# Pool-engine row gathers in the edge and dense stages: block announcements moved into the next block's issue, with paced DMA issue

A Trainium2 kernel in raw Bass, reviewed for correctness before it was run.

## The reference

~~~python
import numpy as np
import jax
import jax.numpy as jnp
def _softmax(x, axis=-1):
    return jax.nn.softmax(x, axis=axis)
def _gelu(x):
    return jax.nn.gelu(x, approximate=True)
def _silu(x):
    return jax.nn.silu(x)
def _sigmoid(x):
    return jax.nn.sigmoid(x)
def _layernorm(x, axis=-1, eps=1e-05):
    m = jnp.mean(x, axis=axis, keepdims=True)
    v = jnp.var(x, axis=axis, keepdims=True)
    return (x - m) / jnp.sqrt(v + eps)
def _scatter_add(tgt, idx, src, axis=0):
    return tgt.at[idx].add(src)
def _segment_sum(src, seg, n):
    return jax.ops.segment_sum(src, seg, n)
kernel_name = 'mk_gnn_preln_d2_gnn_r8_247c67'
def setup_inputs(seed: int=0):
    np.random.seed(seed)
    _w = jnp.asarray
    def _rec_inputs():
        import jax
        import jax.numpy as jnp
        _gk = jax.random.key(seed)
        x = -0.000202 + 1 * jax.random.normal(jax.random.fold_in(_gk, 1), (12500, 128), jnp.float32)
        src = jax.random.randint(jax.random.fold_in(_gk, 2), (200000,), 0, 12500, jnp.int32)
        dst = jnp.minimum((12500 * jax.random.uniform(jax.random.fold_in(_gk, 3), (200000,)) ** 2.0).astype(jnp.int32), 99999)
        _o = jnp.argsort(dst, stable=True)
        src = src[_o]
        dst = dst[_o]
        edge_attr_16 = 0.000254156 + 0.999948 * jax.random.normal(jax.random.fold_in(_gk, 12), (200000, 16), jnp.float32)
        return (x, src, dst, edge_attr_16)
    x, src, dst, edge_attr_16 = _rec_inputs()
    def _L0_gnn_setup():
        import jax, jax.numpy as jnp
        import numpy as np
        N_NODES = 6250
        N_EDGES = 100000
        D = 128
        key = jax.random.key(seed)
        k1, k2, k3, k4, k5 = jax.random.split(key, 5)
        N = jax.random.normal(k1, (N_NODES, D), dtype=jnp.float32)
        W1 = jax.random.normal(k2, (D, D), dtype=jnp.float32) * (1.0 / np.sqrt(D))
        w2 = jax.random.normal(k3, (D,), dtype=jnp.float32) * (1.0 / np.sqrt(D))
        src = jax.random.randint(k4, (N_EDGES,), 0, N_NODES, dtype=jnp.int32)
        dst = jax.random.randint(k5, (N_EDGES,), 0, N_NODES, dtype=jnp.int32)
        return {'N': N, 'W1': W1, 'w2': w2, 'src': src, 'dst': dst}
    _L0_gnn_all = _L0_gnn_setup()
    _L0_gnn_in = {k: v for k, v in _L0_gnn_all.items() if k in ('W1', 'w2')}
    del _L0_gnn_all
    def _L1_gnn_setup():
        import jax, jax.numpy as jnp
        import numpy as np
        N_NODES = 6250
        N_EDGES = 100000
        IN_CH = 128
        HIDDEN = 16
        HEADS = 8
        OUT_CH = 128
        EDGE_DIM = 16
        def _lin_params(key, fan_in, fan_out, bias=True):
            k1, k2 = jax.random.split(key)
            s = 1.0 / np.sqrt(fan_in)
            W = jax.random.uniform(k1, (fan_in, fan_out), jnp.float32, -s, s)
            if bias:
                b = jax.random.uniform(k2, (fan_out,), jnp.float32, -s, s)
                return (W, b)
            return W
        def transformer_conv(x, src, dst, edge_attr, Wq, bq, Wk, bk, Wv, bv, We, Ws, bs, heads, concat):
            N = x.shape[0]
            E = src.shape[0]
            C = Wq.shape[1] // heads
            q = (x @ Wq + bq).reshape(N, heads, C)
            k = (x @ Wk + bk).reshape(N, heads, C)
            v = (x @ Wv + bv).reshape(N, heads, C)
            e = (edge_attr @ We).reshape(E, heads, C)
            key_e = k[src] + e
            alpha = jnp.sum(q[dst] * key_e, axis=-1) / jnp.sqrt(jnp.asarray(C, x.dtype))
            m = jax.ops.segment_max(alpha, dst, num_segments=N)
            p = jnp.exp(alpha - m[dst])
            denom = jax.ops.segment_sum(p, dst, num_segments=N)
            w = p / (denom[dst] + 1e-16)
            msg = (v[src] + e) * w[..., None]
            agg = jax.ops.segment_sum(msg.reshape(E, heads * C), dst, num_segments=N).reshape(N, heads, C)
            out = agg.reshape(N, heads * C) if concat else agg.mean(axis=1)
            return out + (x @ Ws + bs)
        key = jax.random.key(seed)
        ks = jax.random.split(key, 16)
        x = jax.random.normal(ks[0], (N_NODES, IN_CH), jnp.float32)
        edge_index = jax.random.randint(ks[1], (2, N_EDGES), 0, N_NODES, jnp.int64)
        edge_attr = jax.random.normal(ks[2], (N_EDGES, EDGE_DIM), jnp.float32)
        HC0 = HEADS * HIDDEN
        Wq0, bq0 = _lin_params(ks[3], IN_CH, HC0)
        Wk0, bk0 = _lin_params(ks[4], IN_CH, HC0)
        Wv0, bv0 = _lin_params(ks[5], IN_CH, HC0)
        We0 = _lin_params(ks[6], EDGE_DIM, HC0, bias=False)
        Ws0, bs0 = _lin_params(ks[7], IN_CH, HC0)
        Wq1, bq1 = _lin_params(ks[8], HC0, OUT_CH)
        Wk1, bk1 = _lin_params(ks[9], HC0, OUT_CH)
        Wv1, bv1 = _lin_params(ks[10], HC0, OUT_CH)
        We1 = _lin_params(ks[11], EDGE_DIM, OUT_CH, bias=False)
        Ws1, bs1 = _lin_params(ks[12], HC0, OUT_CH)
        return dict(x=x, edge_index=edge_index, edge_attr=edge_attr, Wq0=Wq0, bq0=bq0, Wk0=Wk0, bk0=bk0, Wv0=Wv0, bv0=bv0, We0=We0, Ws0=Ws0, bs0=bs0, Wq1=Wq1, bq1=bq1, Wk1=Wk1, bk1=bk1, Wv1=Wv1, bv1=bv1, We1=We1, Ws1=Ws1, bs1=bs1)
    _L1_gnn_all = _L1_gnn_setup()
    _L1_gnn_in = {k: v for k, v in _L1_gnn_all.items() if k in ('Wq0', 'bq0', 'Wk0', 'bk0', 'Wv0', 'bv0', 'We0', 'Ws0', 'bs0', 'Wq1', 'bq1', 'Wk1', 'bk1', 'Wv1', 'bv1', 'We1', 'Ws1', 'bs1')}
    del _L1_gnn_all
    return {'x': x, 'src': src, 'dst': dst, 'edge_attr_16': edge_attr_16, 'L0_gnn_W1': _L0_gnn_in['W1'], 'L0_gnn_w2': _L0_gnn_in['w2'], 'L1_gnn_Wq0': _L1_gnn_in['Wq0'], 'L1_gnn_bq0': _L1_gnn_in['bq0'], 'L1_gnn_Wk0': _L1_gnn_in['Wk0'], 'L1_gnn_bk0': _L1_gnn_in['bk0'], 'L1_gnn_Wv0': _L1_gnn_in['Wv0'], 'L1_gnn_bv0': _L1_gnn_in['bv0'], 'L1_gnn_We0': _L1_gnn_in['We0'], 'L1_gnn_Ws0': _L1_gnn_in['Ws0'], 'L1_gnn_bs0': _L1_gnn_in['bs0'], 'L1_gnn_Wq1': _L1_gnn_in['Wq1'], 'L1_gnn_bq1': _L1_gnn_in['bq1'], 'L1_gnn_Wk1': _L1_gnn_in['Wk1'], 'L1_gnn_bk1': _L1_gnn_in['bk1'], 'L1_gnn_Wv1': _L1_gnn_in['Wv1'], 'L1_gnn_bv1': _L1_gnn_in['bv1'], 'L1_gnn_We1': _L1_gnn_in['We1'], 'L1_gnn_Ws1': _L1_gnn_in['Ws1'], 'L1_gnn_bs1': _L1_gnn_in['bs1']}
def reference(x, src, dst, edge_attr_16, L0_gnn_W1, L0_gnn_w2, L1_gnn_Wq0, L1_gnn_bq0, L1_gnn_Wk0, L1_gnn_bk0, L1_gnn_Wv0, L1_gnn_bv0, L1_gnn_We0, L1_gnn_Ws0, L1_gnn_bs0, L1_gnn_Wq1, L1_gnn_bq1, L1_gnn_Wk1, L1_gnn_bk1, L1_gnn_Wv1, L1_gnn_bv1, L1_gnn_We1, L1_gnn_Ws1, L1_gnn_bs1):
    import jax
    import jax.numpy as jnp
    def _L0_gnn_ref(N, W1, w2, src, dst):
        import jax, jax.numpy as jnp
        import numpy as np
        N_NODES = 6250
        N_EDGES = 100000
        D = 128
        n_nodes = N.shape[0]
        logit = jnp.tanh(N @ W1.T) @ w2
        e = logit[src]
        seg_max = jax.ops.segment_max(e, dst, num_segments=n_nodes)
        seg_max = jnp.where(jnp.isfinite(seg_max), seg_max, 0.0)
        ex = jnp.exp(e - seg_max[dst])
        denom = jax.ops.segment_sum(ex, dst, num_segments=n_nodes)
        a = ex / denom[dst]
        Np = jax.ops.segment_sum(a[:, None] * N[src], dst, num_segments=n_nodes)
        return Np
    def _L1_gnn_ref(x, edge_index, edge_attr, Wq0, bq0, Wk0, bk0, Wv0, bv0, We0, Ws0, bs0, Wq1, bq1, Wk1, bk1, Wv1, bv1, We1, Ws1, bs1):
        import jax, jax.numpy as jnp
        import numpy as np
        N_NODES = 6250
        N_EDGES = 100000
        IN_CH = 128
        HIDDEN = 16
        HEADS = 8
        OUT_CH = 128
        EDGE_DIM = 16
        def _lin_params(key, fan_in, fan_out, bias=True):
            k1, k2 = jax.random.split(key)
            s = 1.0 / np.sqrt(fan_in)
            W = jax.random.uniform(k1, (fan_in, fan_out), jnp.float32, -s, s)
            if bias:
                b = jax.random.uniform(k2, (fan_out,), jnp.float32, -s, s)
                return (W, b)
            return W
        def transformer_conv(x, src, dst, edge_attr, Wq, bq, Wk, bk, Wv, bv, We, Ws, bs, heads, concat):
            N = x.shape[0]
            E = src.shape[0]
            C = Wq.shape[1] // heads
            q = (x @ Wq + bq).reshape(N, heads, C)
            k = (x @ Wk + bk).reshape(N, heads, C)
            v = (x @ Wv + bv).reshape(N, heads, C)
            e = (edge_attr @ We).reshape(E, heads, C)
            key_e = k[src] + e
            alpha = jnp.sum(q[dst] * key_e, axis=-1) / jnp.sqrt(jnp.asarray(C, x.dtype))
            m = jax.ops.segment_max(alpha, dst, num_segments=N)
            p = jnp.exp(alpha - m[dst])
            denom = jax.ops.segment_sum(p, dst, num_segments=N)
            w = p / (denom[dst] + 1e-16)
            msg = (v[src] + e) * w[..., None]
            agg = jax.ops.segment_sum(msg.reshape(E, heads * C), dst, num_segments=N).reshape(N, heads, C)
            out = agg.reshape(N, heads * C) if concat else agg.mean(axis=1)
            return out + (x @ Ws + bs)
        src, dst = (edge_index[0], edge_index[1])
        h = transformer_conv(x, src, dst, edge_attr, Wq0, bq0, Wk0, bk0, Wv0, bv0, We0, Ws0, bs0, heads=HEADS, concat=True)
        h = jax.nn.relu(h)
        out = transformer_conv(h, src, dst, edge_attr, Wq1, bq1, Wk1, bk1, Wv1, bv1, We1, Ws1, bs1, heads=1, concat=False)
        return out
    edge_index = jnp.stack([src, dst])
    h = jnp.maximum(_layernorm(x, axis=-1), 0.0)
    x = x + _L0_gnn_ref(h, L0_gnn_W1, L0_gnn_w2, src, dst)
    h = jnp.maximum(_layernorm(x, axis=-1), 0.0)
    x = x + _L1_gnn_ref(h, edge_index, edge_attr_16, L1_gnn_Wq0, L1_gnn_bq0, L1_gnn_Wk0, L1_gnn_bk0, L1_gnn_Wv0, L1_gnn_bv0, L1_gnn_We0, L1_gnn_Ws0, L1_gnn_bs0, L1_gnn_Wq1, L1_gnn_bq1, L1_gnn_Wk1, L1_gnn_bk1, L1_gnn_Wv1, L1_gnn_bv1, L1_gnn_We1, L1_gnn_Ws1, L1_gnn_bs1)
    return x
_drawn_inputs = setup_inputs
def setup_inputs(seed=0):
    import zlib
    import numpy as np
    out = dict(_drawn_inputs(seed))
    spreads = {}
    factors = {'L1_gnn_bq0': 8.0,
     'L1_gnn_Wk0': 5.486,
     'L1_gnn_bk0': 8.0,
     'L1_gnn_Wq1': 2.832,
     'L1_gnn_bq1': 8.0,
     'L1_gnn_Wk1': 8.0,
     'L1_gnn_bk1': 8.0}
    for name, (base, spread) in spreads.items():
        noise = np.random.default_rng([zlib.crc32(name.encode()), seed]).standard_normal(out[name].shape)
        drawn = base * np.exp(spread * noise) if base else spread * noise
        out[name] = jnp.asarray(drawn.astype(out[name].dtype))
    for name, factor in factors.items():
        out[name] = (out[name] * factor).astype(out[name].dtype)
    return out
~~~

## The kernel before

This version passed the check below.

Parts that the change does not touch are left out, as marked.

~~~python
from contextlib import ExitStack
import concourse.bass as bass
from concourse import mybir
F32 = mybir.dt.float32
I32 = mybir.dt.int32
U32 = mybir.dt.uint32
U16 = mybir.dt.uint16
BF16 = mybir.dt.bfloat16
ALU = mybir.AluOpType
ACT = mybir.ActivationFunctionType
AX = mybir.AxisListType
ds = bass.ds
P = 128
N_NODES = 12500
N_EDGES = 200000
D = 128
HEADS = 8
HEAD_DIM = D // HEADS
EDGE_DIM = 16
NODE_TILES = -(-N_NODES // P)
NODES = NODE_TILES * P
SLOTS = NODE_TILES + 1
J = 4
BLOCKS = -(-N_EDGES // (J * P))
EDGES = BLOCKS * J * P
CHUNKS = -(-BLOCKS * J // P)
EDGE_TILES = CHUNKS * P
ITEMS = BLOCKS + NODE_TILES - 1
U = 8
PACK = 4
GROUPS = ITEMS // PACK
QB = 4
PAD_DST = NODES - 1
ROWS_B = 7
BATCHES = NODE_TILES // ROWS_B
TAIL = EDGE_DIM + 1
ACC_W = D + TAIL
HW = HEAD_DIM + 1
BIG = 2.0 ** 100
FAR = 2.0 ** 99
EDGES_B = J * P
LN_EPS = 1e-5
DEN_EPS = 1e-16
assert ITEMS % U == 0 and NODE_TILES % ROWS_B == 0 and BATCHES % 2 == 0
def rolled(eng, total, unroll, lag, step, begin=None, peel=2):
    assert lag <= unroll
# ... lines 47 to 58 left out
    for n in range(rounds * unroll, total + lag):
        if begin and n % unroll == 0:
            begin(n // unroll)
        step(n, n % unroll)
def settle(g, eng):
    eng.sem_inc(g.settled, 1)
def has(n, total):
    return not isinstance(n, int) or 0 <= n < total
class Signal:
    def __init__(self, sem):
        self.sem, self.base = sem, 0
    def wait(self, eng, n):
        if isinstance(n, int) and self.base + n + 1 <= 0:
            return
        eng.wait_ge(self.sem, n + (self.base + 1))
# ... lines 74 to 94 left out
def sb(g, stack, name, shape, dt=F32):
    return stack.enter_context(g.nc.sbuf_tensor(name, shape, dt))
def pb(g, stack, name, shape):
    return stack.enter_context(g.nc.psum_tensor(name, shape, F32))
def sem(g, name):
    return g.ctx.enter_context(g.nc.semaphore(name))
def buffers(g):
    def scratch(name, shape):
        return g.nc.dram_tensor(name, shape, F32, kind="Internal").ap()
# ... lines 104 to 111 left out
    g.parts = {D: g.nc.dram_tensor("query_parts", [SLOTS * P, 3 * D], BF16, kind="Internal").ap()}
# ... lines 113 to 119 left out
    g.item_words = sb(g, ctx, "item_words", [1, GROUPS], I32)
    g.block_ends = sb(g, ctx, "block_ends", [1, 392], I32)
    g.ident_b = sb(g, ctx, "ident_b", [P, P], BF16)
    g.iota_b = sb(g, ctx, "iota_b", [P, P], BF16)
# ... lines 124 to 127 left out
def prepare(g):
    nc, t = g.nc, g.t
    ident, tile_base, neg_big, ln_eps = g.ident, g.tile_base, g.neg_big, g.ln_eps
    dst_cols, last_cols, src_cols = g.dst_cols, g.last_cols, g.src_cols
    item_words, block_ends, resets, row_scratch = g.item_words, g.block_ends, g.resets, g.row_scratch
    g.settled = sem(g, "settled")
    s_const = sem(g, "const_ready")
# ... lines 135 to 138 left out
    with ExitStack() as ph:
# ... lines 140 to 208 left out
        def _(dve):
# ... lines 210 to 248 left out
            v.memset(jump[0:1, BLOCKS:392], 0.0).then_inc(s_dve, 1)
            v.tensor_copy(block_ends[:], end[:]).then_inc(s_dve, 1)
            dve.wait_ge(s_const, 11)
            v.tensor_copy(g.iota_b[:], iota_ni[:])
# ... lines 253 to 326 left out
def hidden_stage(g):
# ... lines 328 to 330 left out
    V, S_, T_ = nc.vector, nc.scalar, nc.tensor
# ... lines 332 to 446 left out
class Items:
    def __init__(self, g, eng, lag=U):
        self.g, self.eng, self.lag = g, eng, lag
    def begin(self, r):
        self.known, self.words = {}, {}
        for w in range((U - self.lag) // PACK, 2 * U // PACK):
            at = r * (U // PACK) + (w - U // PACK)
            if not isinstance(at, int) or 0 <= at < GROUPS:
                self.words[w] = self.eng.value_load(self.g.item_words[0:1, ds(at, 1)])
    def _unpacked(self, k, tile):
        if (k, tile) not in self.known:
            word = self.words[k // PACK]
            if k % PACK == 0:
                value = (word >> 9) & 127 if tile else word & 511
            else:
                value = self._unpacked(k - 1, tile) + ((word >> (14 + 2 * (k % PACK) + tile)) & 1)
            self.known[k, tile] = self.g.nc.s_assert_within(
                self.eng.snap(value), 0, NODE_TILES if tile else BLOCKS - 1,
                skip_runtime_bounds_check_because="the item list was clamped to it on the chip")
        return self.known[k, tile]
    def block(self, u, lag=0):
        return self._unpacked(U + u - lag, 0)
    def tile(self, u, lag=0):
        return self._unpacked(U + u - lag, 1)
EDGE_SIGNALS = ("rel", "onehot", "kv", "prod", "alpha", "scan", "ends", "shown", "peak", "fresh_max",
                "drop", "kept_max", "gap", "message", "scaled", "summed",
                "onehotT", "query", "attrT", "edge", "alphaT", "prefix", "tile_max", "edge_max",
                "partial",
                "onehotT_sb", "attrT_sb", "onehot32", "rows", "absent", "factor", "weight")
def edge_signals(g):
    g.edge = {k: Signal(sem(g, "edge_" + k)) for k in EDGE_SIGNALS}
    g.block_words_loaded = [sem(g, f"block_words_loaded{k}") for k in range(U)]
    g.attrs_loaded = [sem(g, f"attrs_loaded{k}") for k in range(U)]
    g.query_loaded = [sem(g, f"query_loaded{k}") for k in range(QB)]
    g.resets_base = g.attrs_base = g.query_base = 0
    g.gathered = [sem(g, f"gathered{k}") for k in range(8)]
    g.gathered_base = [0] * 8
    g.blocks_ready, g.blocks_base = sem(g, "blocks_ready"), 0
def blocks_gathered(g, ring_blocks):
    g.blocks_base += BLOCKS
    for k in range(ring_blocks):
        g.gathered_base[k] += len(range(k, BLOCKS, ring_blocks)) * 16 * J
def edge_stage(g, kind, rows, width, heads, ring_blocks):
    nc, t = g.nc, g.t
    V, S_, T_ = nc.vector, nc.scalar, nc.tensor
    E, H, R = g.edge, heads, ring_blocks
    pool_k, multi, single = kind == "pool", kind == "multi", kind == "single"
    acc_w = {"pool": D + 1, "multi": H * HW, "single": ACC_W}[kind]
    query_w = ACC_W if single else D
    gathered, blocks_ready, blocks_base = g.gathered, g.blocks_ready, g.blocks_base
    gathered_base = list(g.gathered_base)
    ring_read = E["kv" if multi else "rows"]
    resets_base, attrs_base, query_base = g.resets_base, g.attrs_base, g.query_base
    with ExitStack() as ph:
        ring = sb(g, ph, f"ring_{kind}", [P, R, J, width])
        rel = sb(g, ph, f"rel_{kind}", [P, U, J])
        onehot = sb(g, ph, f"onehot_{kind}", [P, U, J, P], BF16)
        onehotT = sb(g, ph, f"onehotT_{kind}", [P, U, J, P], BF16)
        reset = sb(g, ph, f"reset_{kind}", [J * H, U, P])
        prefix = sb(g, ph, f"prefix_{kind}", [J * H, 2, P])
        ends = sb(g, ph, f"ends_{kind}", [P, 2, J, H + 1], BF16)
        absent = sb(g, ph, f"absent_{kind}", [P, 2, J])
        shown = sb(g, ph, f"shown_{kind}", [P, 2, J, H])
        peak = sb(g, ph, f"peak_{kind}", [P, 2, H])
        fresh = sb(g, ph, f"fresh_{kind}", [P, 2, H], BF16)
        drop = sb(g, ph, f"drop_{kind}", [P, 2, H])
        factor = sb(g, ph, f"factor_{kind}", [P, 4, H])
        gap = sb(g, ph, f"gap_{kind}", [P, 2, J, H])
        if multi:
            kv = sb(g, ph, "kv", [P, 4, J, 2, D])
            prod = sb(g, ph, "prod_multi", [P, J, D])
            onehot32 = sb(g, ph, "onehot32", [P, 2, J, P])
            message = sb(g, ph, "message_multi", [P, 2, J, H, HW])
            attr = sb(g, ph, "attr_multi", [P, U, J, EDGE_DIM])
            attrT = sb(g, ph, "attrT", [J * EDGE_DIM, 2, P])
            w_edge = sb(g, ph, "w_edge", [J * EDGE_DIM, J, D])
        else:
            weight = sb(g, ph, f"weight_{kind}", [P, 2, J])
            message = sb(g, ph, f"message_{kind}", [P, 2, J, P])
            row = sb(g, ph, f"row_{kind}", [P, U, J, ACC_W if single else width])
        if single:
            prod = sb(g, ph, "prod_single", [P, J, ACC_W])
        if not pool_k:
            alpha = sb(g, ph, f"alpha_{kind}", [P, U, J * H])
            query = sb(g, ph, f"query_{kind}", [P, QB, 3, query_w], BF16)
        ps_s = pb(g, ph, f"ps_s_{kind}", [P, J * P])
        ps_q = pb(g, ph, f"ps_q_{kind}", [P, J, D])
        ps_e = pb(g, ph, f"ps_e_{kind}", [P, 512])
        ps_a = pb(g, ph, f"ps_a_{kind}", [P, 512])
        ps_f = pb(g, ph, f"ps_f_{kind}", [P, 512])
        ps_m = pb(g, ph, f"ps_m_{kind}", [P, 512])
        ps_x = pb(g, ph, f"ps_x_{kind}", [P, 512])
        ps_p = pb(g, ph, f"ps_p_{kind}", [P, 512])
        turned = ps_s[:, 0:J * P // 2].bitcast(BF16).rearrange("p (j n) -> p j n", j=J)
        tile_max = ps_m[:, 0:J * (H + 1)].rearrange("p (j h) -> p j h", j=J)
        edge_max = ps_x[:, 0:J * H].rearrange("p (j h) -> p j h", j=J)
        tail_q = ps_e[:, 0:J * TAIL].rearrange("p (j c) -> p j c", j=J)
        block = ph.enter_context(nc.Block())
        def logits(u):
            return row[:, u, :, D + 1] if pool_k else alpha[:, u]
        def in_ring(items, u, lag, a, b):
            slot = ds(items.block(u, lag) & (R - 1), 1)
            return ring[:, slot, :, a:b].rearrange("p r j w -> p (r j) w")
        @block.gpsimd
        def _(pool):
            items_done = None
            for n in range(BLOCKS):
                u = n % R
                if n >= R:
                    pool.wait_ge(ring_read.sem, items_done + ring_read.base)
                    settle(g, pool)
                for j in range(J):
                    c = n * J + j
                    pool.indirect_dma_start(
                        out=ring[:, u, j, :], out_offset=None, in_=rows,
                        in_offset=bass.IndirectOffsetOnAxis(ap=g.src_cols[:, c:c + 1], axis=0),
                    ).then_inc(gathered[u], 16)
                if R <= n + 1 < BLOCKS:
                    items_done = pool.value_load(g.block_ends[0:1, n + 1 - R:n + 2 - R], min_val=1, max_val=ITEMS)
                pool.wait_ge(gathered[u], gathered_base[u] + (n // R + 1) * 16 * J)
                pool.sem_inc(blocks_ready, 1)
        @block.sync
        def _(sp):
            if multi:
                sp.wait_ge(g.w_edge_clear, 1)
                for j in range(J):
                    sp.dma_start(w_edge[j * EDGE_DIM:(j + 1) * EDGE_DIM, j, :], t["L1_gnn_We0"])\
                      .then_inc(g.w_edge_loaded, 16)
            items = Items(g, sp, 0)
            def step(n, u):
                b = items.block(u)
                E["scan"].wait(sp, n - U)
                settle(g, sp)
                src = g.resets[ds(b * J, J), :]
                if H > 1:
                    src = src.unsqueeze(1).to_broadcast([J, H, P])
                sp.dma_start(reset[:, u], src).then_inc(g.block_words_loaded[u], 16)
                if not pool_k:
                    E["query"].wait(sp, n - QB)
                    settle(g, sp)
                    sp.dma_start(query[:, u % QB].rearrange("p a c -> p (a c)"),
                                 g.parts[query_w].rearrange("(t p) c -> p t c", p=P)[:, ds(items.tile(u), 1), :]
                                 .rearrange("p t c -> p (t c)")).then_inc(g.query_loaded[u % QB], 16)
                    E["attrT" if multi else "partial"].wait(sp, n - U)
                    settle(g, sp)
                    sp.dma_start(attr[:, u] if multi else row[:, u, :, D:D + EDGE_DIM],
                                 t["edge_attr_16"].rearrange("(k p) c -> p k c", p=P)[:, ds(b * J, J), :])\
                      .then_inc(g.attrs_loaded[u], 16)
            rolled(sp, ITEMS, U, 0, step, items.begin, peel=ITEMS // U)
        def loaded(eng, sems, base, n, u):
            per = 16 // len(sems)
            eng.wait_ge(sems[u % len(sems)], n * per + (16 - (u % len(sems)) * per + base))
        @block.vector
        def _(dve):
            items = Items(g, dve, 5)
            if multi:
                V.memset(w_edge[:], 0.0).then_inc(g.w_edge_clear, 1)
            if single:
                V.memset(row[:, :, :, ACC_W - 1:ACC_W], 1.0)
            V.memset(g.run_max[:], -BIG)
            V.memset(g.acc[:], 0.0).then_inc(g.acc_clear, 1)
            dve.wait_ge(g.acc_clear, 1 + ("pool", "multi", "single").index(kind))
            def step(n, u):
                m1, u1 = n - 1, (u - 1) % U
                m2, u2, p2 = n - 2, (u - 2) % U, u % 2
                m3, u3, p3 = n - 3, (u - 3) % U, (u - 3) % 2
                m4, u4, p4 = n - 4, (u - 4) % U, u % 2
                m5, f5 = n - 5, (u - 5) % 4
                if has(n, ITEMS):
                    V.tensor_scalar(rel[:, u], g.dst_cols[:, ds(items.block(u) * J, J)],
                                    g.tile_base[:, ds(items.tile(u), 1)], None, ALU.subtract)\
                     .then_inc(E["rel"].sem, 1)
                if has(m5, ITEMS):
                    a5 = g.acc[:, ds(items.tile(u, 5), 1), 0:acc_w]
                if multi and has(m5, ITEMS):
                    E["factor"].wait(dve, m5)
                    E["summed"].wait(dve, m5 - 1)
                    a5h = a5.rearrange("p t (h c) -> p (t h) c", h=H)
                    V.tensor_tensor(out=a5h, in0=a5h, in1=factor[:, f5].unsqueeze(2).to_broadcast([P, H, HW]),
                                    op=ALU.mult).then_inc(E["scaled"].sem, 1)
                if has(m3, ITEMS):
                    E["tile_max"].wait(dve, m3)
                    E["absent"].wait(dve, m3)
                    V.tensor_tensor(out=shown[:, p3], in0=tile_max[:, :, 0:H],
                                    in1=absent[:, p3].unsqueeze(2).to_broadcast([P, J, H]), op=ALU.add)\
                     .then_inc(E["shown"].sem, 1)
                if has(m2, ITEMS):
                    E["alphaT"].wait(dve, m2)
                    E["prefix"].wait(dve, m2 - 2)
                    loaded(dve, g.block_words_loaded, resets_base, m2, u2)
                    V.tensor_tensor_scan(prefix[:, p2], reset[:, u2], ps_a[0:J * H, 0:P], -BIG, ALU.add, ALU.max)\
                     .then_inc(E["scan"].sem, 1)
                if has(n, ITEMS):
                    E["rel"].wait(dve, n)
                    E["partial"].wait(dve, n - U)
                    for j in range(J):
                        i = V.tensor_scalar(onehot[:, u, j], g.iota_b[:], rel[:, u, j:j + 1], None, ALU.is_equal)
                    i.then_inc(E["onehot"].sem, 1)
                if has(m3, ITEMS):
                    E["shown"].wait(dve, m3)
                    V.tensor_reduce(peak[:, p3], shown[:, p3].rearrange("p j h -> p h j"), AX.X, ALU.max)\
                     .then_inc(E["peak"].sem, 1)
                if multi and has(m1, ITEMS):
                    E["edge"].wait(dve, m1)
                    E["message"].wait(dve, m1 - 4)
                    dve.wait_ge(blocks_ready, items.block(u, 1) + (1 + blocks_base))
                    V.tensor_tensor(out=kv[:, u1 % 4],
                                    in0=in_ring(items, u, 1, 0, 2 * D).rearrange("p j (a c) -> p j a c", a=2),
                                    in1=ps_e[:].rearrange("p (j c) -> p j c", j=J).unsqueeze(2)
                                    .to_broadcast([P, J, 2, D]), op=ALU.add).then_inc(E["kv"].sem, 1)
                if has(m3, ITEMS):
                    kept = g.run_max[:, ds(items.tile(u, 3), 1), 0:H].rearrange("p t h -> p (t h)")
                    E["peak"].wait(dve, m3)
                    E["kept_max"].wait(dve, m3 - 1)
                    E["edge_max"].wait(dve, m3 - 2)
                    V.tensor_tensor(out=fresh[:, p3], in0=peak[:, p3], in1=kept, op=ALU.max)\
                     .then_inc(E["fresh_max"].sem, 1)
                if has(m4, ITEMS):
                    E["weight"].wait(dve, m4)
                    E["partial"].wait(dve, m4 - 2)
                    if multi:
# ... lines 668 to 681 left out
                if has(m5, ITEMS):
# ... lines 683 to 692 left out
                    i.then_inc(E["summed"].sem, 1)
                if has(m1, ITEMS) and not pool_k:
                    E["query"].wait(dve, m1)
                    E["alpha"].wait(dve, m1 - 1)
# ... lines 697 to 706 left out
                if has(m2, ITEMS):
# ... lines 708 to 711 left out
                    V.tensor_tensor(out=ends[:, p2, :, 0:H],
                                    in0=ps_f[:, 0:J * H].rearrange("p (j h) -> p j h", j=J),
                                    in1=last.to_broadcast([P, J, H]), op=ALU.mult).then_inc(E["ends"].sem, 1)
                if has(m1, ITEMS) and not pool_k:
                    E["prod"].wait(dve, m1)
                    V.tensor_reduce(alpha[:, u1], prod[:].rearrange("p j (h c) -> p (j h) c", h=H), AX.X, ALU.add)\
# ... lines 718 to 728 left out
        def _(pe):
            if multi:
                pe.wait_ge(g.w_edge_loaded, 16 * J)
            def step(n, u):
                m2, u2, p2 = n - 2, (u - 2) % U, u % 2
                m3, u3, p3 = n - 3, (u - 3) % U, (u - 3) % 2
                m5, u5, p5 = n - 5, (u - 5) % U, (u - 5) % 2
                if multi and has(n, ITEMS):
                    loaded(pe, g.attrs_loaded, attrs_base, n, u)
                    E["onehotT_sb"].wait(pe, n - 1)
# ... lines 739 to 765 left out
                if has(m2, ITEMS):
# ... lines 767 to 769 left out
                    T_.transpose(ps_f[:, 0:J * H], prefix[:, p2], g.ident[0:J * H, 0:J * H])\
                      .then_inc(E["prefix"].sem, 1)
                if multi and has(n, ITEMS):
                    E["attrT_sb"].wait(pe, n)
                    E["kv"].wait(pe, n - 1)
# ... lines 775 to 783 left out
                if has(m2, ITEMS):
# ... lines 785 to 789 left out
                    i.then_inc(E["tile_max"].sem, 1)
                if not pool_k and has(n, ITEMS):
                    loaded(pe, g.query_loaded, query_base, n, u)
                    E["onehotT_sb"].wait(pe, n)
# ... lines 794 to 797 left out
                                          start=(k == 0), stop=(k == 2))
                        for k in range(3 if single else 0):
                            i = T_.matmul(tail_q[:, j], onehotT[:, u, j], query[:, u % QB, k, D:ACC_W],
                                          start=(k == 0), stop=(k == 2))
                    i.then_inc(E["query"].sem, 1)
            rolled(pe, ITEMS, U, 5, step, peel=ITEMS // U)
        @block.scalar
        def _(act):
            items = Items(g, act, 0)
            copied = D if single else width
            def step(n, u):
                m2, p2 = n - 2, u % 2
                m3, u3, p3, f3 = n - 3, (u - 3) % U, (u - 3) % 2, (u - 3) % 4
                if multi and has(n, ITEMS):
                    E["attrT"].wait(act, n)
                    E["edge"].wait(act, n - 2)
                    S_.activation(attrT[:, u % 2], ps_s[0:J * EDGE_DIM, 0:P], ACT.Copy)\
                      .then_inc(E["attrT_sb"].sem, 1)
                if has(n, ITEMS):
                    E["onehotT"].wait(act, n)
                    E["edge_max"].wait(act, n - U)
                    S_.activation(onehotT[:, u], turned, ACT.Copy).then_inc(E["onehotT_sb"].sem, 1)
                if multi and has(m3, ITEMS):
                    E["partial"].wait(act, m3 - 2)
                    S_.activation(onehot32[:, p3], onehot[:, u3], ACT.Copy).then_inc(E["onehot32"].sem, 1)
                if has(m2, ITEMS):
                    E["tile_max"].wait(act, m2)
                    E["shown"].wait(act, m2 - 2)
                    S_.activation(absent[:, p2], tile_max[:, :, H], ACT.Identity, bias=g.neg_big[:])\
                      .then_inc(E["absent"].sem, 1)
                if not multi and has(n, ITEMS):
                    E["partial"].wait(act, n - U)
                    act.wait_ge(blocks_ready, items.block(u) + (1 + blocks_base))
                    settle(g, act)
                    S_.activation(row[:, u, :, 0:copied], in_ring(items, u, 0, 0, copied), ACT.Copy)\
                      .then_inc(E["rows"].sem, 1)
                if has(m3, ITEMS):
                    E["drop"].wait(act, m3)
                    E["summed"].wait(act, m3 - 4)
                    S_.activation(factor[:, f3], drop[:, p3], ACT.Exp).then_inc(E["factor"].sem, 1)
                    E["gap"].wait(act, m3)
                    if multi:
                        E["partial"].wait(act, m3 - 2)
                        i = S_.activation(message[:, p3, :, :, HEAD_DIM:HW].rearrange("p j h c -> p j (h c)"),
                                          gap[:, p3], ACT.Exp)
                    else:
                        E["message"].wait(act, m3 - 2)
                        i = S_.activation(weight[:, p3].unsqueeze(2), gap[:, p3], ACT.Exp)
                    i.then_inc(E["weight"].sem, 1)
            rolled(act, ITEMS, U, 3, step, None if multi else items.begin, peel=ITEMS // U)
    for k in EDGE_SIGNALS:
        used = {"kv": multi, "attrT": multi, "edge": multi, "attrT_sb": multi, "scaled": multi,
                "prod": not pool_k, "alpha": not pool_k, "query": not pool_k, "onehot32": multi, "rows": not multi}.get(k, True)
        E[k].base += ITEMS if used else 0
    blocks_gathered(g, R)
    g.resets_base += ITEMS * 16 // U
    g.attrs_base += 0 if pool_k else ITEMS * 16 // U
    g.query_base += 0 if pool_k else ITEMS * 16 // QB
DENSE_SIGNALS = ("rows", "rowT", "rowT_sb", "score", "mask", "start", "low", "prob", "factor", "probT", "probT_sb",
                 "partial", "summed")
def dense_signals(g):
    g.flat = {k: Signal(sem(g, "flat_" + k)) for k in DENSE_SIGNALS}
def dense_stage(g, kind, rows, width, ring_blocks):
    nc, t = g.nc, g.t
    V, S_, T_ = nc.vector, nc.scalar, nc.tensor
    E, R = g.flat, ring_blocks
    single = kind == "single"
    acc_w = ACC_W if single else D + 1
    row_w = ACC_W if single else width
    copied = D if single else width
    gathered, blocks_ready, blocks_base = g.gathered, g.blocks_ready, g.blocks_base
    gathered_base = list(g.gathered_base)
    resets_base, attrs_base, query_base = g.resets_base, g.attrs_base, g.query_base
    with ExitStack() as ph:
        ring = sb(g, ph, f"ring_{kind}", [P, R, J, width])
        row = sb(g, ph, f"row_{kind}", [P, U, J, row_w])
        dst = sb(g, ph, f"dst_{kind}", [P, U, EDGES_B], U16)
        mask = sb(g, ph, f"mask_{kind}", [P, 2, EDGES_B], BF16)
        start = sb(g, ph, f"start_{kind}", [P, 2, 1])
        low = sb(g, ph, f"low_{kind}", [P, 2, 1])
        masked = sb(g, ph, f"masked_{kind}", [P, 2, EDGES_B])
        prob = sb(g, ph, f"prob_{kind}", [P, 2, EDGES_B])
        probT = sb(g, ph, f"probT_{kind}", [P, 2, J, P])
        factor = sb(g, ph, f"factor_{kind}", [P, 4, 1])
        if single:
            rowT = sb(g, ph, "rowT", [P, 2, EDGES_B])
            cols = sb(g, ph, "cols", [P, QB, P])
            cols_tail = sb(g, ph, "cols_tail", [TAIL, QB, P])
            edge_tail = sb(g, ph, "edge_tail", [TAIL, U, EDGES_B])
            ps_r = [pb(g, ph, f"ps_r{k}", [P, EDGES_B]) for k in range(2)]
        ps_s = [pb(g, ph, f"ps_s_{kind}{k}", [P, EDGES_B]) for k in range(2)]
        ps_t = [pb(g, ph, f"ps_t_{kind}{k}", [P, EDGES_B]) for k in range(2)]
        ps_p = [pb(g, ph, f"ps_p_{kind}{k}", [P, 512]) for k in range(2)]
        block = ph.enter_context(nc.Block())
        def in_ring(items, u, a, b):
            slot = ds(items.block(u) & (R - 1), 1)
            return ring[:, slot, :, a:b].rearrange("p r j w -> p (r j) w")
        @block.gpsimd
        def _(pool):
            items_done = None
            for n in range(BLOCKS):
                u = n % R
                if n >= R:
                    pool.wait_ge(E["rows"].sem, items_done + E["rows"].base)
                    settle(g, pool)
                for j in range(J):
                    c = n * J + j
                    pool.indirect_dma_start(
                        out=ring[:, u, j, :], out_offset=None, in_=rows,
                        in_offset=bass.IndirectOffsetOnAxis(ap=g.src_cols[:, c:c + 1], axis=0),
                    ).then_inc(gathered[u], 16)
                if R <= n + 1 < BLOCKS:
                    items_done = pool.value_load(g.block_ends[0:1, n + 1 - R:n + 2 - R], min_val=1, max_val=ITEMS)
                pool.wait_ge(gathered[u], gathered_base[u] + (n // R + 1) * 16 * J)
                pool.sem_inc(blocks_ready, 1)
        def landed(eng, sems, base, n, u, per_item=16):
            per = per_item // len(sems)
            eng.wait_ge(sems[u % len(sems)], n * per + (per_item - (u % len(sems)) * per + base))
        @block.sync
        def _(sp):
            items = Items(g, sp, 0)
            def step(n, u):
                b = items.block(u)
                E["mask"].wait(sp, n - U)
                settle(g, sp)
                sp.dma_start(dst[:, u], t["dst_rows"][ds(b, 1), :].to_broadcast([P, EDGES_B]))\
                  .then_inc(g.block_words_loaded[u], 16)
                if single:
                    tile = items.tile(u)
                    E["score"].wait(sp, n - QB)
                    settle(g, sp)
                    sp.dma_start(cols[:, u % QB], g.query_cols[ds(tile, 1), 0:D, :].rearrange("t c n -> (t c) n"))\
                      .then_inc(g.query_loaded[u % QB], 16)
                    sp.dma_start(cols_tail[:, u % QB],
                                 g.query_cols[ds(tile, 1), D:ACC_W, :].rearrange("t c n -> (t c) n"))\
                      .then_inc(g.query_loaded[u % QB], 16)
                    E["partial"].wait(sp, n - U)
                    settle(g, sp)
                    sp.dma_start(edge_tail[:, u], t["edge_cols"][:, ds(b * EDGES_B, EDGES_B)])\
                      .then_inc(g.attrs_loaded[u], 16)
                    sp.dma_start(row[:, u, :, D:D + EDGE_DIM],
                                 t["edge_attr_16"].rearrange("(k p) c -> p k c", p=P)[:, ds(b * J, J), :])\
                      .then_inc(g.attrs_loaded[u], 16)
            rolled(sp, ITEMS, U, 0, step, items.begin, peel=ITEMS // U)
        @block.vector
        def _(dve):
            items = Items(g, dve, 2)
            if single:
                V.memset(row[:, :, :, ACC_W - 1:ACC_W], 1.0)
                V.memset(g.acc[:], 0.0)
            V.memset(low[:], FAR).then_inc(g.acc_clear, 1)
            dve.wait_ge(g.acc_clear, 1 + ("pool", "multi", "single").index(kind))
            def step(n, u):
                m1, u1, p1 = n - 1, (u - 1) % U, (u - 1) % 2
                m2, p2, f2 = n - 2, u % 2, (u - 2) % 4
                if has(n, ITEMS):
                    p = u % 2
                    landed(dve, g.block_words_loaded, resets_base, n, u)
                    E["low"].wait(dve, n - 2)
                    V.tensor_scalar(mask[:, p], dst[:, u], g.node_ids[:, ds(items.tile(u), 1)], BIG,
                                    ALU.not_equal, ALU.mult).then_inc(E["mask"].sem, 1)
                    E["low"].wait(dve, n - 1)
                    E["factor"].wait(dve, n - 2)
                    V.tensor_scalar(start[:, p], low[:, 1 - p], g.fresh_tile[:, ds(n, 1)], FAR, ALU.add, ALU.min)\
                     .then_inc(E["start"].sem, 1)
                    E["mask"].wait(dve, n)
                    E["start"].wait(dve, n)
                    E["score"].wait(dve, n)
                    E["prob"].wait(dve, n - 2)
                    settle(g, dve)
                    V.tensor_tensor_reduce(out=masked[:, p], in0=mask[:, p], in1=ps_s[p][:], scale=1.0,
                                           scalar=start[:, p], op0=ALU.add, op1=ALU.min, accum_out=low[:, p])\
                     .then_inc(E["low"].sem, 1)
                if has(m2, ITEMS):
                    a2 = g.acc[:, ds(items.tile(u, 2), 1), 0:acc_w].rearrange("p t c -> p (t c)")
                    E["partial"].wait(dve, m2)
                    E["factor"].wait(dve, m2)
                    E["summed"].wait(dve, m2 - 1)
                    V.scalar_tensor_tensor(out=a2, in0=a2, scalar=factor[:, f2], in1=ps_p[p2][:, 0:acc_w],
                                           op0=ALU.mult, op1=ALU.add).then_inc(E["summed"].sem, 1)
                if has(m1, ITEMS):
                    E["probT"].wait(dve, m1)
                    E["partial"].wait(dve, m1 - 2)
                    V.tensor_copy(probT[:, p1].rearrange("p j n -> p (j n)"), ps_t[p1][:])\
                     .then_inc(E["probT_sb"].sem, 1)
            rolled(dve, ITEMS, U, 2, step, items.begin, peel=ITEMS // U)
        @block.tensor
        def _(pe):
            def step(n, u):
                m1, u1, p1 = n - 1, (u - 1) % U, (u - 1) % 2
                m2, p2 = n - 2, u % 2
                m3, u3, p3 = n - 3, (u - 3) % U, (u - 3) % 2
                if has(m1, ITEMS):
                    E["low"].wait(pe, m1 - 2)
                    if single:
                        E["rowT_sb"].wait(pe, m1)
                        landed(pe, g.query_loaded, query_base, m1, u1, 32)
                        settle(g, pe)
                        T_.matmul(ps_s[p1][:], cols[:, u1 % QB], rowT[:, p1], start=True, stop=False)
                        landed(pe, g.attrs_loaded, attrs_base, m1, u1, 32)
                        settle(g, pe)
                        T_.matmul(ps_s[p1][:], cols_tail[:, u1 % QB], edge_tail[:, u1], start=False, stop=True)\
                          .then_inc(E["score"].sem, 1)
                    else:
                        E["rows"].wait(pe, m1)
                        settle(g, pe)
                        for j in range(J):
                            i = T_.transpose(ps_s[p1][:, j * P:(j + 1) * P],
                                             row[:, u1, j, D + 1:D + 2].to_broadcast([P, P]), g.ident[:])
                        i.then_inc(E["score"].sem, 1)
                if single and has(n, ITEMS):
                    E["rows"].wait(pe, n)
                    E["rowT_sb"].wait(pe, n - 2)
                    settle(g, pe)
                    for j in range(J):
# ... lines 1013 to 1031 left out
        def _(act):
            items = Items(g, act, 0)
            def step(n, u):
# ... lines 1035 to 1045 left out
                if has(n, ITEMS):
                    E["partial"].wait(act, n - U)
                    act.wait_ge(blocks_ready, items.block(u) + (1 + blocks_base))
                    settle(g, act)
                    S_.activation(row[:, u, :, 0:copied], in_ring(items, u, 0, copied), ACT.Copy)\
# ... lines 1051 to 1057 left out
    for k in DENSE_SIGNALS:
        E[k].base += 0 if k in ("rowT", "rowT_sb") and not single else ITEMS
    blocks_gathered(g, R)
    g.resets_base += ITEMS * 16 // U
# ... lines 1062 to 1065 left out
def norm_front(g, dve, n, u, x, stat, agg, std, rstd, out, free):
    V, D_ = g.nc.vector, g.dense
# ... lines 1068 to 1085 left out
def split(g, dve, n, x, parts):
    V, D_ = g.nc.vector, g.dense
# ... lines 1088 to 1099 left out
def project_stage(g):
    nc, t, ident, acc = g.nc, g.t, g.ident, g.acc
    V, S_, T_ = nc.vector, nc.scalar, nc.tensor
    D_ = g.dense
# ... lines 1104 to 1214 left out
def fold_stage(g):
    nc, t, ident, acc = g.nc, g.t, g.ident, g.acc
    V, S_, T_ = nc.vector, nc.scalar, nc.tensor
    D_ = g.dense
# ... lines 1219 to 1359 left out
def output_stage(g):
    nc, t, ident, acc = g.nc, g.t, g.ident, g.acc
    V, S_, T_ = nc.vector, nc.scalar, nc.tensor
    D_ = g.dense
# ... lines 1364 to 1461 left out
def kernel(**inputs):
# ... lines 1463 to 1466 left out
    t = {k: nc.dram_tensor("in_" + k, v.shape, mybir.dt.from_np(v.dtype), kind="ExternalInput").ap()
         for k, v in arrays.items()}
    t["out"] = nc.dram_tensor("out", [NODES, D], F32, kind="ExternalOutput").ap()
# ... lines 1470 to 1473 left out
~~~

## The change

The gather loop used to drain all four indirect DMAs of a block before it issued the next block's, which left the queue empty at every block boundary. The new loop announces block n-1 only after the first two gathers of block n have been issued, so transfers overlap across blocks. Count-based waits on the ring slot's semaphore keep the number of gathers in flight small. The `block_ends` load moves into the `j` loop, where it is still issued right after the last gather of the block.

~~~diff
--- before.py
+++ after.py
@@ -549,8 +549,11 @@
             return ring[:, slot, :, a:b].rearrange("p r j w -> p (r j) w")
         @block.gpsimd
         def _(pool):
             items_done = None
+            def announce(n):
+                pool.wait_ge(gathered[n % R], gathered_base[n % R] + (n // R + 1) * 16 * J)
+                pool.sem_inc(blocks_ready, 1)
             for n in range(BLOCKS):
                 u = n % R
                 if n >= R:
                     pool.wait_ge(ring_read.sem, items_done + ring_read.base)
@@ -560,12 +563,15 @@
                     pool.indirect_dma_start(
                         out=ring[:, u, j, :], out_offset=None, in_=rows,
                         in_offset=bass.IndirectOffsetOnAxis(ap=g.src_cols[:, c:c + 1], axis=0),
                     ).then_inc(gathered[u], 16)
-                if R <= n + 1 < BLOCKS:
-                    items_done = pool.value_load(g.block_ends[0:1, n + 1 - R:n + 2 - R], min_val=1, max_val=ITEMS)
-                pool.wait_ge(gathered[u], gathered_base[u] + (n // R + 1) * 16 * J)
-                pool.sem_inc(blocks_ready, 1)
+                    if j == 1 and n >= 1:
+                        announce(n - 1)
+                    if j == J - 1 and R <= n + 1 < BLOCKS:
+                        items_done = pool.value_load(g.block_ends[0:1, n + 1 - R:n + 2 - R], min_val=1, max_val=ITEMS)
+                    if j % 2 == 1:
+                        pool.wait_ge(gathered[u], gathered_base[u] + n // R * 16 * J + 16 * j)
+            announce(BLOCKS - 1)
         @block.sync
         def _(sp):
             if multi:
                 sp.wait_ge(g.w_edge_clear, 1)
@@ -894,8 +900,11 @@
             return ring[:, slot, :, a:b].rearrange("p r j w -> p (r j) w")
         @block.gpsimd
         def _(pool):
             items_done = None
+            def announce(n):
+                pool.wait_ge(gathered[n % R], gathered_base[n % R] + (n // R + 1) * 16 * J)
+                pool.sem_inc(blocks_ready, 1)
             for n in range(BLOCKS):
                 u = n % R
                 if n >= R:
                     pool.wait_ge(E["rows"].sem, items_done + E["rows"].base)
@@ -905,12 +914,15 @@
                     pool.indirect_dma_start(
                         out=ring[:, u, j, :], out_offset=None, in_=rows,
                         in_offset=bass.IndirectOffsetOnAxis(ap=g.src_cols[:, c:c + 1], axis=0),
                     ).then_inc(gathered[u], 16)
-                if R <= n + 1 < BLOCKS:
-                    items_done = pool.value_load(g.block_ends[0:1, n + 1 - R:n + 2 - R], min_val=1, max_val=ITEMS)
-                pool.wait_ge(gathered[u], gathered_base[u] + (n // R + 1) * 16 * J)
-                pool.sem_inc(blocks_ready, 1)
+                    if j == 1 and n >= 1:
+                        announce(n - 1)
+                    if j == J - 1 and R <= n + 1 < BLOCKS:
+                        items_done = pool.value_load(g.block_ends[0:1, n + 1 - R:n + 2 - R], min_val=1, max_val=ITEMS)
+                    if j == J - 1:
+                        pool.wait_ge(gathered[u], gathered_base[u] + n // R * 16 * J + 16 * j)
+            announce(BLOCKS - 1)
         def landed(eng, sems, base, n, u, per_item=16):
             per = per_item // len(sems)
             eng.wait_ge(sems[u % len(sems)], n * per + (per_item - (u % len(sems)) * per + base))
         @block.sync
~~~

## The check

The check is the build for the chip, then a run in the instruction-level simulator with its race detector on. The run must end, and the outputs must be finite and agree with the reference within bounds. The ways it can end:

A. it passes
B. a data race: two accesses to the same memory (SBUF, PSUM or DRAM) that nothing orders, a PSUM bank conflict among them
C. a semaphore race: a wait that different increments can meet, or an increment or clear that is not ordered with a wait and can change what the wait sees
D. deadlock or hang: instructions wait on each other for ever, whether the build finds the cycle, the simulator stops, or the run times out
E. NaN or inf turns up in an output or on the way
F. wrong values: finite, but they differ from the reference by more than the check allows
G. a read of memory that was never written or still holds another tile's data, or an access out of bounds
H. the build refuses the kernel: no space, an operand or instruction that the hardware rules do not allow, or a check of the builder such as low-precision accumulation
I. the chip stops the program with an error

## The review, before the run

**Announcements.** `announce(n - 1)` runs at `j == 1` for n = 1..BLOCKS-1, and `announce(BLOCKS - 1)` follows the loop. `blocks_ready` therefore still rises by exactly BLOCKS, in block order, from one engine. This agrees with `blocks_gathered`. Each announcement waits for `gathered_base + (n // R + 1) * 64`, the full count of that slot's four DMAs. A consumer that passes `blocks_ready >= b + 1 + base` therefore has landed rows. Safe.

**Slot reuse.** Slot u is rewritten only after `pool.wait_ge(ring_read.sem, items_done + ring_read.base)` and `settle`. `items_done` is loaded at `j == J - 1` of block n and used at the top of block n+1, before the next load. The index `n + 1 - R` is unchanged. Safe.

**Deadlock.** At the top of block n+1, Pool needs the readers of block n+1-R to finish. By then blocks 0..n-1 are announced, so R >= 2 is enough. The readers are `kv` on Vector and `rows` on Scalar. They need only blocks up to their own, and nothing earlier in their steps waits for a later block. The mask `R - 1` implies a power of two and there are eight `gathered` semaphores. R = 1 would make the ring pointless and is unlikely.

**Reuse of `gathered[u]` across blocks.** Block n-1+R raises the same semaphore as block n-1. Its first gather is issued after `announce(n - 1)` has passed the full count, for R >= 2. Rounds on one semaphore do not overlap.

**Gathers in flight.** In the edge stage one is left after `j == 3`, three exist just before the announcement, and three again after the next pair. The dense stage peaks at four, as before. Queue capacity is not worse than in the passing version.

**Partial waits: least trust.** In the edge stage the code runs `if j % 2 == 1: pool.wait_ge(gathered[u], gathered_base[u] + n // R * 16 * J + 16 * j)`.

- For n = 0, gathers j = 0 and j = 1 are both issued, each with `.then_inc(gathered[u], 16)`. Pool then waits for base + 16 while 32 increments are outstanding.
- Nothing orders the two gathers. Either one's 16 can satisfy the wait, as can a mixture of engine increments from both.
- At `j == 3` the threshold is base + 48 against 64 issued. The gather left out may be the fourth, or an earlier one that the +16 wait did not establish.
- The dense stage has the same form at `j == J - 1`: 48 of 64, with four unordered gathers that could supply it.

The Trainium skill's page on DMA bandwidth and descriptors says that two in-flight DMAs on one semaphore can meet an intermediate threshold together before the earlier one has landed. It says that only the complete count identifies landed data.

No data use depends on the partial wait, because the later announcement waits for all 64. Output values and memory ordering therefore look right. A detector that requires each wait to be met by a determinate set of increments would still object at the first `j == 1` wait, or at the dense wait of block 0 if that stage runs first. The older code shown gives each in-flight slot its own semaphore and waits for every increment issued on it, so it is no precedent for a partial count. The wait passes only if gathers from one queue count as completing in order, or if pacing waits are tolerated. No line of the code settles that.

**Remaining items.** Shapes, source columns, dtypes and numerics are untouched. No new buffer or PSUM access appears. The gathers still write all four `ring[:, u, j, :]` parts.

Chances: A 0.41, B 0.03, C 0.50, D 0.03, E 0.005, F 0.01, G 0.005, H 0.005, I 0.005.

Forecast: C.

## The result

The version failed with a semaphore race.

~~~text
SemaphoreRace: Pool (I-811) waits for semaphore $189 gathered0 >= 48, which can be met by Pool (I-799) (incremented it to 16), Pool (I-802) (incremented it to 32), Pool (I-805) (incremented it to 48) and also by Pool (I-802) (incremented it to 32), Pool (I-805) (incremented it to 48), Pool (I-808) (incremented it to 64): on hardware the wait may pass after either.
~~~

## The repair

A later version passed the same check. Against the failing version:

~~~diff
--- before.py
+++ after.py
@@ -473,25 +473,25 @@
                 "onehotT", "query", "attrT", "edge", "alphaT", "prefix", "tile_max", "edge_max",
                 "partial",
                 "onehotT_sb", "attrT_sb", "onehot32", "rows", "absent", "factor", "weight")
 def edge_signals(g):
     g.edge = {k: Signal(sem(g, "edge_" + k)) for k in EDGE_SIGNALS}
     g.block_words_loaded = [sem(g, f"block_words_loaded{k}") for k in range(U)]
     g.attrs_loaded = [sem(g, f"attrs_loaded{k}") for k in range(U)]
     g.query_loaded = [sem(g, f"query_loaded{k}") for k in range(QB)]
     g.resets_base = g.attrs_base = g.query_base = 0
-    g.gathered = [sem(g, f"gathered{k}") for k in range(8)]
-    g.gathered_base = [0] * 8
+    g.gathered = [[sem(g, f"gathered{k}{j}") for j in range(J)] for k in range(2)]
+    g.gathered_base = [0, 0]
     g.blocks_ready, g.blocks_base = sem(g, "blocks_ready"), 0
-def blocks_gathered(g, ring_blocks):
+def blocks_gathered(g):
     g.blocks_base += BLOCKS
-    for k in range(ring_blocks):
-        g.gathered_base[k] += len(range(k, BLOCKS, ring_blocks)) * 16 * J
+    for k in range(2):
+        g.gathered_base[k] += len(range(k, BLOCKS, 2)) * 16
 def edge_stage(g, kind, rows, width, heads, ring_blocks):
     nc, t = g.nc, g.t
     V, S_, T_ = nc.vector, nc.scalar, nc.tensor
     E, H, R = g.edge, heads, ring_blocks
     pool_k, multi, single = kind == "pool", kind == "multi", kind == "single"
     acc_w = {"pool": D + 1, "multi": H * HW, "single": ACC_W}[kind]
     query_w = ACC_W if single else D
     gathered, blocks_ready, blocks_base = g.gathered, g.blocks_ready, g.blocks_base
     gathered_base = list(g.gathered_base)
@@ -544,38 +544,41 @@
         block = ph.enter_context(nc.Block())
         def logits(u):
             return row[:, u, :, D + 1] if pool_k else alpha[:, u]
         def in_ring(items, u, lag, a, b):
             slot = ds(items.block(u, lag) & (R - 1), 1)
             return ring[:, slot, :, a:b].rearrange("p r j w -> p (r j) w")
         @block.gpsimd
         def _(pool):
             items_done = None
+            def landed_row(n, j):
+                pool.wait_ge(gathered[n % 2][j], gathered_base[n % 2] + (n // 2 + 1) * 16)
             def announce(n):
-                pool.wait_ge(gathered[n % R], gathered_base[n % R] + (n // R + 1) * 16 * J)
+                for j in range(J):
+                    landed_row(n, j)
                 pool.sem_inc(blocks_ready, 1)
             for n in range(BLOCKS):
                 u = n % R
                 if n >= R:
                     pool.wait_ge(ring_read.sem, items_done + ring_read.base)
                     settle(g, pool)
                 for j in range(J):
                     c = n * J + j
                     pool.indirect_dma_start(
                         out=ring[:, u, j, :], out_offset=None, in_=rows,
                         in_offset=bass.IndirectOffsetOnAxis(ap=g.src_cols[:, c:c + 1], axis=0),
-                    ).then_inc(gathered[u], 16)
+                    ).then_inc(gathered[n % 2][j], 16)
                     if j == 1 and n >= 1:
                         announce(n - 1)
                     if j == J - 1 and R <= n + 1 < BLOCKS:
                         items_done = pool.value_load(g.block_ends[0:1, n + 1 - R:n + 2 - R], min_val=1, max_val=ITEMS)
                     if j % 2 == 1:
-                        pool.wait_ge(gathered[u], gathered_base[u] + n // R * 16 * J + 16 * j)
+                        landed_row(n, j - 1)
             announce(BLOCKS - 1)
         @block.sync
         def _(sp):
             if multi:
                 sp.wait_ge(g.w_edge_clear, 1)
                 for j in range(J):
                     sp.dma_start(w_edge[j * EDGE_DIM:(j + 1) * EDGE_DIM, j, :], t["L1_gnn_We0"])\
                       .then_inc(g.w_edge_loaded, 16)
             items = Items(g, sp, 0)
@@ -849,19 +852,19 @@
                     else:
                         E["message"].wait(act, m3 - 2)
                         i = S_.activation(weight[:, p3].unsqueeze(2), gap[:, p3], ACT.Exp)
                     i.then_inc(E["weight"].sem, 1)
             rolled(act, ITEMS, U, 3, step, None if multi else items.begin, peel=ITEMS // U)
     for k in EDGE_SIGNALS:
         used = {"kv": multi, "attrT": multi, "edge": multi, "attrT_sb": multi, "scaled": multi,
                 "prod": not pool_k, "alpha": not pool_k, "query": not pool_k, "onehot32": multi, "rows": not multi}.get(k, True)
         E[k].base += ITEMS if used else 0
-    blocks_gathered(g, R)
+    blocks_gathered(g)
     g.resets_base += ITEMS * 16 // U
     g.attrs_base += 0 if pool_k else ITEMS * 16 // U
     g.query_base += 0 if pool_k else ITEMS * 16 // QB
 DENSE_SIGNALS = ("rows", "rowT", "rowT_sb", "score", "mask", "start", "low", "prob", "factor", "probT", "probT_sb",
                  "partial", "summed")
 def dense_signals(g):
     g.flat = {k: Signal(sem(g, "flat_" + k)) for k in DENSE_SIGNALS}
 def dense_stage(g, kind, rows, width, ring_blocks):
     nc, t = g.nc, g.t
@@ -895,38 +898,41 @@
         ps_t = [pb(g, ph, f"ps_t_{kind}{k}", [P, EDGES_B]) for k in range(2)]
         ps_p = [pb(g, ph, f"ps_p_{kind}{k}", [P, 512]) for k in range(2)]
         block = ph.enter_context(nc.Block())
         def in_ring(items, u, a, b):
             slot = ds(items.block(u) & (R - 1), 1)
             return ring[:, slot, :, a:b].rearrange("p r j w -> p (r j) w")
         @block.gpsimd
         def _(pool):
             items_done = None
+            def landed_row(n, j):
+                pool.wait_ge(gathered[n % 2][j], gathered_base[n % 2] + (n // 2 + 1) * 16)
             def announce(n):
-                pool.wait_ge(gathered[n % R], gathered_base[n % R] + (n // R + 1) * 16 * J)
+                for j in range(J):
+                    landed_row(n, j)
                 pool.sem_inc(blocks_ready, 1)
             for n in range(BLOCKS):
                 u = n % R
                 if n >= R:
                     pool.wait_ge(E["rows"].sem, items_done + E["rows"].base)
                     settle(g, pool)
                 for j in range(J):
                     c = n * J + j
                     pool.indirect_dma_start(
                         out=ring[:, u, j, :], out_offset=None, in_=rows,
                         in_offset=bass.IndirectOffsetOnAxis(ap=g.src_cols[:, c:c + 1], axis=0),
-                    ).then_inc(gathered[u], 16)
+                    ).then_inc(gathered[n % 2][j], 16)
                     if j == 1 and n >= 1:
                         announce(n - 1)
                     if j == J - 1 and R <= n + 1 < BLOCKS:
                         items_done = pool.value_load(g.block_ends[0:1, n + 1 - R:n + 2 - R], min_val=1, max_val=ITEMS)
                     if j == J - 1:
-                        pool.wait_ge(gathered[u], gathered_base[u] + n // R * 16 * J + 16 * j)
+                        landed_row(n, j - 1)
             announce(BLOCKS - 1)
         def landed(eng, sems, base, n, u, per_item=16):
             per = per_item // len(sems)
             eng.wait_ge(sems[u % len(sems)], n * per + (per_item - (u % len(sems)) * per + base))
         @block.sync
         def _(sp):
             items = Items(g, sp, 0)
             def step(n, u):
                 b = items.block(u)
@@ -1063,19 +1069,19 @@
                       .then_inc(E["rows"].sem, 1)
                     if single:
                         E["rowT"].wait(act, n)
                         E["score"].wait(act, n - 2)
                         settle(g, act)
                         S_.activation(rowT[:, u % 2], ps_r[u % 2][:], ACT.Copy).then_inc(E["rowT_sb"].sem, 1)
             rolled(act, ITEMS, U, 2, step, items.begin, peel=ITEMS // U)
     for k in DENSE_SIGNALS:
         E[k].base += 0 if k in ("rowT", "rowT_sb") and not single else ITEMS
-    blocks_gathered(g, R)
+    blocks_gathered(g)
     g.resets_base += ITEMS * 16 // U
     g.attrs_base += ITEMS * 32 // U if single else 0
     g.query_base += ITEMS * 32 // QB if single else 0
 def waits_of_buffer(eng, sems, base, n, u):
     eng.wait_ge(sems[u], n * 8 + (16 - 8 * u + base))
 def norm_front(g, dve, n, u, x, stat, agg, std, rstd, out, free):
     V, D_ = g.nc.vector, g.dense
     for j in range(ROWS_B):
         i = V.bn_stats(stat[:, u, j], x[:, u, j])
~~~

## Why

**The fault.** Four gathers of one block raise one semaphore through `.then_inc(gathered[u], 16)`. The change adds waits for part of that total. In the dense stage the wait is

`pool.wait_ge(gathered[u], gathered_base[u] + n // R * 16 * J + 16 * j)`, under `if j == J - 1`.

In the edge stage the same expression stands under `if j % 2 == 1`.

**Arithmetic.** The message names `gathered0 >= 48`. With base 0, a threshold of 48 means `n // R` is 0 and j is 3. Slot 0 then gives n = 0, which is block 0 of the first stage to use these semaphores.

Four gathers have been issued by then: I-799, I-802, I-805 and I-808. They offer 64 in all. The wait I-811 needs 48, so any three of the four are enough.

The tool prints two such sets. One is I-799, I-802, I-805, the three the wait meant. The other is I-802, I-805, I-808, which leaves out the first gather. Nothing orders the completions of the four, so the wait does not say which gathers have landed.

**Which stage.** The message fits the dense stage. In the edge stage a wait for 16 stands after `j == 1` of block 0, with 32 outstanding, and that earlier wait is not the one reported. The gather numbers are also evenly spaced, with no extra instruction between the second and third. This is an inference, because the stage calls in `build` are left out. The edge waits have the same defect by the same arithmetic, but no run above reports them.

**The repair.**

- `g.gathered = [[sem(g, f"gathered{k}{j}") for j in range(J)] for k in range(2)]` gives each gather position its own semaphore, for even and odd blocks separately. The total stays at eight.
- `.then_inc(gathered[n % 2][j], 16)` makes each gather the only one in flight on its semaphore. Block n+2 reuses the semaphore, and its gathers are issued after `announce(n)`, which stands in block n+1 and waits for all four.
- `landed_row` waits for `gathered_base[n % 2] + (n // 2 + 1) * 16`, which is every increment issued on that semaphore so far. One set of increments can meet it.
- The pacing waits become `landed_row(n, j - 1)`, so each names one definite gather.

This cures the ambiguity and does more than silence the checker. The pacing rule changes slightly: it now waits for one particular gather instead of a count.

`announce` loops over j because the count is now spread over four semaphores. `blocks_gathered(g)` and its 16 per block keep the bases in step. Both are bookkeeping for the new layout. The repair keeps the delayed `announce(n - 1)` and the moved `value_load`, so neither was the cause.

**Not settled.** Whether a version with the delayed `announce(n - 1)`, the old semaphores and no partial waits would pass is not run. The speed effect of either pacing is not shown.

## On a chip

The ambiguity is real on a chip: the Trainium skill's page on DMA bandwidth and descriptors says that increments from several in-flight DMAs on one semaphore can together reach an intermediate count before the earlier DMA has landed. By the code, the likely harm is only loose pacing, because every read of the ring in the code shown waits for `blocks_ready`, which rises only after the block's full 64. Whether the extra gathers then in flight could do harm is not shown.

## The review in hindsight

The review forecast C and named the cause. The deciding step was to count the outstanding increments against the threshold: "48 of 64, with four unordered gathers that could supply it". It also allowed for "the dense wait of block 0 if that stage runs first", which fits the message. It rightly separated this from data safety, since the announcement still waits for all 64.

There is one real flaw. The paragraph on gathers in flight says "one is left after `j == 3`" and concludes "Queue capacity is not worse than in the passing version". That treats a count of 48 as three finished gathers, the very assumption the next paragraph rejects. The missing 16 may be spread over all four gathers, and two more are issued before `announce(n - 1)`. Up to six can then be unfinished, where the old loop allowed four. This did not affect the forecast.

## What to carry to other kernels

When a change adds a wait for fewer increments than are outstanding on a semaphore, count the DMAs that could supply them. If more than one set can reach the threshold, the wait does not say which DMAs have landed, and the checker can refuse it, as here, even when no data use depends on it. To pace DMAs one by one, give each one in flight its own semaphore and wait for everything issued on it so far.
